# A change to a kernel

A Trainium2 kernel in raw Bass. Each change is traced through the code before it is run; then its result is given, and at the end why.

## The inputs

From the reference program:

~~~python
kernel_name = 'mk_dlrm_tower_d1_rec_r8_1dcc26'
~~~

The reference program's inputs, by name, type and shape:

~~~text
dense_ctx: float32 [512, 16]
ids: int32 [512, 32]
tbl_0: float32 [12500, 256]
tbl_1: float32 [1250, 256]
tbl_2: float32 [12500, 256]
tbl_3: float32 [1000, 256]
tbl_4: float32 [12500, 256]
tbl_5: float32 [1250, 256]
tbl_6: float32 [1250, 256]
tbl_7: float32 [1250, 256]
tbl_8: float32 [1250, 256]
tbl_9: float32 [12500, 256]
tbl_10: float32 [12500, 256]
tbl_11: float32 [1250, 256]
tbl_12: float32 [1000, 256]
tbl_13: float32 [1000, 256]
tbl_14: float32 [1250, 256]
tbl_15: float32 [1250, 256]
tbl_16: float32 [12500, 256]
tbl_17: float32 [12500, 256]
tbl_18: float32 [1250, 256]
tbl_19: float32 [1000, 256]
tbl_20: float32 [12500, 256]
tbl_21: float32 [1250, 256]
tbl_22: float32 [1250, 256]
tbl_23: float32 [1250, 256]
tbl_24: float32 [1000, 256]
tbl_25: float32 [1250, 256]
tbl_26: float32 [1250, 256]
tbl_27: float32 [1250, 256]
tbl_28: float32 [1000, 256]
tbl_29: float32 [1000, 256]
tbl_30: float32 [1000, 256]
tbl_31: float32 [1250, 256]
W_top1: float32 [512, 512]
b_top1: float32 [512]
W_top2: float32 [512, 256]
b_top2: float32 [256]
W_top3: float32 [256, 1]
~~~

## The kernel

This version passes the check below.

~~~python
from contextlib import ExitStack
import concourse.bass as bass
import numpy as np
from concourse import mybir
F32 = mybir.dt.float32
I32 = mybir.dt.int32
ALU = mybir.AluOpType
ACT = mybir.ActivationFunctionType
P = 128
B = 512
F = 32
D = 256
KD = D // P
CTX = 16
H1, H2 = 512, 256
KH1, KH2 = H1 // P, H2 // P
J = P // F
TILES = B // J
UNIT = 8
UNITS = TILES // UNIT
GRAM_PAIRS = TILES // 2
RING = 8
XT_RING = 8
S = F // 2
Q = 4
MM = S // Q
N = 128
WARM = 14
FIRST = 4
BATCHES = 4
BT = TILES // BATCHES
HOT = (1, 2)
LAST = BATCHES - 1
HOT_ROWS = (1000, 1000, 1000, 1250)
HF = len(HOT_ROWS)
HOT_FIELD = F - HF
CHUNKS = [-(-r // P) for r in HOT_ROWS]
CHUNK_AT = [sum(CHUNKS[:f]) for f in range(HF)]
MOST = max(CHUNKS)
def chunk_rows(f, c):
    return min(P, HOT_ROWS[f] - P * c)
A = 4
GATHERS = HOT_FIELD // A
PAIR = [p for b in range(BATCHES)
        for p in ([(b, v, i) for v in range(2) for i in range(GATHERS)] if b in HOT
                  else [(b, t) for t in range(BT // 2)])]
PAIRS = len(PAIR)
LAST_PAIR = PAIRS - 1
PLAIN = [p for p in range(PAIRS) if PAIR[p][0] not in HOT]
def gram_of(p):
    b, t = PAIR[p]
    return BT // 2 * b + t
def pairs_before(q):
    b, t = divmod(q, BT // 2)
    return PAIR.index((b, t // UNIT, GATHERS - 1) if b in HOT else (b, t)) + 1
GRAMS = []
for step in range(PAIRS):
    at = sum(map(len, GRAMS))
    due = [q for q in range(at, GRAM_PAIRS) if pairs_before(q) <= step]
    GRAMS.append(due[:2] if len(due) >= UNIT or (len(due) > 1 and PAIR[step][0] not in HOT) else due[:1])
STEP = {q: step for step in range(PAIRS) for q in GRAMS[step]}
ENDED = [[q // 4 for q in GRAMS[step] if q % 4 == 3] for step in range(PAIRS)]
TURN = []
for b in range(LAST):
    step = STEP[BT // 2 * b + BT // 2 - 1] + 2
    while max(map(len, GRAMS[step:step + 4])) > 1:
        step += 1
    TURN.append(step)
SHARE = 22
HOT_FROM = 6
def passes(step):
    layers = [{4: 16, 5: 4}.get(step - t, 10 if 0 <= step - t < 4 else 0) for t in TURN]
    return 4 + 8 * len(GRAMS[step]) + sum(layers)
HOT_LIST = [(HF * h + f, k, c) for h in range(len(HOT)) for f in range(HF) for k in range(KD) for c in range(CHUNKS[f])]
HOTS, at = [], 0
for step in range(PAIRS):
    many = max(0, (SHARE - passes(step)) // 2) if step >= HOT_FROM else 0
    HOTS.append(HOT_LIST[at:at + many])
    at += len(HOTS[-1])
HOT_BEGINS = {f: min(s for s in range(PAIRS) if any(x[0] == f for x in HOTS[s])) for f in range(HF * len(HOT))}
HOT_ENDS = {f: max(s for s in range(PAIRS) if any(x[0] == f for x in HOTS[s])) for f in range(HF * len(HOT))}
LAST_UNIT = UNITS - 1
CELLS = [(j, q) for j in range(J) for q in range(Q)]
DVE_CELLS, ACT_CELLS = CELLS[:9], CELLS[9:]
LAST_CELLS = [CELLS[:7], CELLS[7:13], CELLS[13:]]
LANE = np.arange(F)[:, None]
SLOT = np.arange(S)[None, :]
TAKES_UPPER = np.where(LANE < S, LANE >= SLOT, LANE - S < SLOT)
def samples(batch):
    return slice(batch * N, (batch + 1) * N)
def dlrm_tower(nc, table, ids, eye, takes_upper, ctx_t, w1z, w1c, b1, w2, b2, w3, y):
    with ExitStack() as stack:
        def sbuf(name, shape, dt=F32):
            return stack.enter_context(nc.sbuf_tensor(name, shape, dt))
        def psum(name, shape):
            return stack.enter_context(nc.psum_tensor(name, shape, F32))
        def sem(name):
            return stack.enter_context(nc.semaphore(name))
        ids_sb = sbuf("ids_sb", [P, B // J + 1], I32)
        row_number = sbuf("row_number", [P, B // J], I32)
        rows = sbuf("rows", [P, RING, D])
        identity = sbuf("identity", [P, P])
        b1_sb = sbuf("b1_sb", [P, KH1])
        b2_sb = sbuf("b2_sb", [P, KH2])
        w3_sb = sbuf("w3_sb", [P, KH2])
        upper_sb = sbuf("upper_sb", [P, UNIT, S], I32)
        row_number_t = sbuf("row_number_t", [P, len(HOT), F], I32)
        hot_number = sbuf("hot_number", [P, len(HOT), J, GATHERS], I32)
        ids_bc = sbuf("ids_bc", [P, J, HF, B // J + 1], I32)
        table_row = sbuf("table_row", [P, MOST], I32)
        hot_table = sbuf("hot_table", [P, sum(CHUNKS), D])
        one_hot = sbuf("one_hot", [P, 2, MOST, J, F])
        hot_xt = sbuf("hot_xt", [P, len(HOT), J, KD, F, F])
        xt = sbuf("xt", [P, XT_RING, 2, KD, P])
        slots = sbuf("slots", [P, 2, UNIT, F])
        z = sbuf("z", [P, MM, B])
        ctx_sb = sbuf("ctx_sb", [P, B])
        w1c_sb = sbuf("w1c_sb", [P, H1])
        w1z_sb = sbuf("w1z_sb", [P, MM, H1])
        w2_sb = sbuf("w2_sb", [P, KH1, H2])
        h1_sb = sbuf("h1_sb", [P, KH1, N])
        h2_sb = sbuf("h2_sb", [P, KH2, N])
        y_sb = sbuf("y_sb", [1, B])
        xt_ps = [psum(f"xt_ps{i}", [P, 2, KD, P]) for i in range(2)]
        gram_ps = [psum(f"gram_ps{i}", [P, UNIT, J, F]) for i in range(2)]
        mlp_ps = psum("mlp_ps", [P, 4, N])
        hot_ps = psum("hot_ps", [P, 2, J, KD, F])
        ids_loaded = sem("ids_loaded")
        identity_loaded = sem("identity_loaded")
        upper_loaded = sem("upper_loaded")
        ctx_loaded = sem("ctx_loaded")
        ctx_cleared = sem("ctx_cleared")
        w1_loaded = sem("w1_loaded")
        b1_loaded = sem("b1_loaded")
        b2_loaded = sem("b2_loaded")
        w3_loaded = sem("w3_loaded")
        w2_loaded = sem("w2_loaded")
        ids_bc_loaded = sem("ids_bc_loaded")
        hot_loaded = [sem(f"hot_table{f}_loaded") for f in range(HF)]
        table_rows = sem("table_rows")
        one_hot_ready = sem("one_hot_ready")
        hot_done = sem("hot_fields_done")
        hot_copied = sem("hot_field_pairs_copied")
        turned = sem("row_numbers_turned")
        hot_numbered = sem("hot_numbered")
        numbered = sem("numbered")
        rows_landed = [sem(f"rows_landed{i}") for i in range(RING)]
        transposed = sem("pairs_transposed")
        xt_ready = [sem("xt_even_ready"), sem("xt_odd_ready")]
        last_xt_ready = [sem("xt_126_ready"), sem("xt_127_ready")]
        gram_ready = sem("gram_pairs_ready")
        blocks_ready = sem("blocks_ready")
        last_blocks_ready = sem("last_blocks_ready")
        slots_ready = sem("slots_ready")
        z_dve = sem("z_dve")
        z_act = sem("z_act")
        z_pool = sem("z_pool")
        h1_done = sem("h1_done")
        h1_ready = sem("h1_ready")
        h2_done = sem("h2_done")
        h2_ready = sem("h2_ready")
        y_done = sem("y_done")
        y_ready = sem("y_ready")
        y_stored = sem("y_stored")
        def h1_ps(batch, n):
            if batch == LAST and n < 2:
                return xt_ps[n][:, 0, 0, :]
            if batch == LAST:
                return gram_ps[0][:, UNIT // 2 * (n - 2)].rearrange("p j f -> p (j f)")
            return mlp_ps[:, n % 2, :]
        def tile_ps(n):
            if n == 2 * PAIRS - 1:
                return hot_ps[:, 0].rearrange("p j k f -> p (j k f)").rearrange("p (k s) -> p k s", k=KD)
            return xt_ps[n // 2 % 2][:, n % 2]
        def product_ps(t):
            if t >= TILES - 2:
                return mlp_ps[:, t % 2, :]
            return gram_ps[t // UNIT % 2][:, t % UNIT].rearrange("p j f -> p (j f)")
        def h2_ps(batch, n):
            if batch == LAST and n == 1:
                return hot_ps[:, 0].rearrange("p j k f -> p (j k f)")[:, 0:N]
            return mlp_ps[:, 2 + n, :]
        def y_ps(batch):
            return mlp_ps[0:1, 0, :]
        def hot_place(pair):
            h, f = divmod(2 * pair, HF)
            return hot_xt[:, h, :, :, :, HOT_FIELD + f:HOT_FIELD + f + 2].rearrange("p j k s f -> p f (j k) s")
        block = stack.enter_context(nc.Block())
        @block.sync
        def _(sp):
            sp.dma_start(ids_sb[:], ids).then_inc(ids_loaded, 16)
            sp.dma_start(identity[:], eye).then_inc(identity_loaded, 16)
            def load_table(f):
                at = table.shape[0] - sum(HOT_ROWS[f:])
                full = HOT_ROWS[f] // P
                held = hot_table[:, CHUNK_AT[f]:CHUNK_AT[f + 1] if f + 1 < HF else sum(CHUNKS), :]
                sp.dma_start(held[:, 0:full, :], table[at:at + P * full, :].rearrange("(c p) d -> p c d", p=P)
                             ).then_inc(hot_loaded[f], 16)
                sp.dma_start(held[0:chunk_rows(f, full), full, :], table[at + P * full:at + HOT_ROWS[f], :]
                             ).then_inc(hot_loaded[f], 16)
            sp.wait_ge(transposed, 1)
            sp.dma_start(upper_sb[:], takes_upper).then_inc(upper_loaded, 16)
            sp.dma_start(ids_bc[:], ids.rearrange("(j f) t -> j f t", f=F)[None, :, HOT_FIELD:F, :]
                         .broadcast_to(ids_bc.shape)).then_inc(ids_bc_loaded, 16)
            load_table(0)
            sp.wait_ge(transposed, 3)
            load_table(1)
            sp.wait_ge(ctx_cleared, 1)
            sp.dma_start(ctx_sb[0:CTX, :], ctx_t).then_inc(ctx_loaded, 16)
            sp.dma_start(w1c_sb[0:CTX, :], w1c).then_inc(ctx_loaded, 16)
            sp.wait_ge(transposed, 6)
            load_table(2)
            sp.dma_start(w1z_sb[:], w1z).then_inc(w1_loaded, 16)
            sp.wait_ge(transposed, 9)
            load_table(3)
            sp.dma_start(b1_sb[:], b1).then_inc(b1_loaded, 16)
            sp.dma_start(w2_sb[:], w2.rearrange("(k p) n -> p k n", p=P)).then_inc(w2_loaded, 16)
            sp.dma_start(b2_sb[:], b2).then_inc(b2_loaded, 16)
            sp.dma_start(w3_sb[:], w3).then_inc(w3_loaded, 16)
            sp.wait_ge(y_ready, LAST + 1)
            sp.dma_start(y.rearrange("b o -> o b"), y_sb[:]).then_inc(y_stored, 16)
            sp.wait_ge(y_stored, 16)
        def spread(engine, copy, cells, done, u):
            engine.wait_ge(slots_ready, u + 1 if u < LAST_UNIT else u + 2)
            b, v = divmod(u, BT // UNIT)
            for j, q in cells:
                held = slots[F * j:F * j + F, u % 2, :, 0:S].rearrange("p g (m q) -> p m g q", q=Q)
                if b in HOT:
                    to = z[F * q:F * q + F, :, samples(b)].rearrange("p m (g j v) -> p m g j v", j=J, v=J)[:, :, :, j, v]
                else:
                    to = z[F * q:F * q + F].rearrange("p m (g j) -> p m g j", j=J)[:, :, UNIT * u:UNIT * (u + 1), j]
                last = copy(to, held[:, :, :, q])
            last.then_inc(done, 1)
        @block.gpsimd
        def _(pool):
            nc.gpsimd.iota(table_row[:], [[P, MOST]], base=0, channel_multiplier=1).then_inc(table_rows, 1)
            def gather(n, numbers):
                nc.gpsimd.indirect_dma_start(
                    rows[:, n % RING, :], None, table, bass.IndirectOffsetOnAxis(ap=numbers, axis=0),
                ).then_inc(rows_landed[n % RING], 16)
            for p in range(PAIRS):
                if p in (0, FIRST // 2):
                    pool.wait_ge(numbered, 1 if p == 0 else 2)
                if p >= RING // 2:
                    pool.wait_ge(transposed, p - RING // 2 + 1)
                b = PAIR[p][0]
                if b in HOT:
                    pool.wait_ge(hot_numbered, 1)
                for n in range(2):
                    if b in HOT:
                        v, i = PAIR[p][1:]
                        gather(2 * p + n, hot_number[:, HOT.index(b), 2 * v + n, i:i + 1])
                    else:
                        t = BT * b + 2 * PAIR[p][1] + n
                        gather(2 * p + n, row_number[:, t:t + 1])
            pool.wait_ge(transposed, PAIRS + 1)
            spread(pool, nc.gpsimd.tensor_copy, CELLS, z_pool, LAST_UNIT - 1)
            spread(pool, nc.gpsimd.tensor_copy, LAST_CELLS[2], z_pool, LAST_UNIT)
        def copy_pair(engine, copy, p):
            engine.wait_ge(transposed, p + 1)
            if PAIR[p][0] in HOT:
                b, v, i = PAIR[p]
                to = hot_xt[:, HOT.index(b), 2 * v:2 * v + 2, :, :, A * i:A * (i + 1)].rearrange("p j k s a -> p (j k) a s")
                held = xt_ps[p % 2][:].rearrange("p n k (a s) -> p (n k) a s", a=A)
                copy(to, held).then_inc(xt_ready[p % 2], 1)
                return
            place = PLAIN.index(p)
            if place >= XT_RING:
                engine.wait_ge(gram_ready, gram_of(PLAIN[place - XT_RING]) + 1)
            copy(xt[:, place % XT_RING], xt_ps[p % 2][:]).then_inc(xt_ready[p % 2], 1)
        LAST_PLACE = len(PLAIN) - 1
        def copy_last(engine, copy, i):
            engine.wait_ge(gram_ready, gram_of(PLAIN[LAST_PLACE - XT_RING]) + 1)
            engine.wait_ge(transposed, LAST_PAIR + 1 + i)
            copy(xt[:, LAST_PLACE % XT_RING, i], tile_ps(2 * LAST_PAIR + i)).then_inc(last_xt_ready[i], 1)
        def take_blocks(engine, copy, quadrants, u, tiles, pairs, done):
            engine.wait_ge(gram_ready, pairs)
            if u >= 2:
                engine.wait_ge(z_dve, u - 1)
                engine.wait_ge(z_act, u - 1)
            for j in quadrants:
                held = gram_ps[u % 2][F * j:F * j + F, tiles, j, :]
                if pairs == GRAM_PAIRS:
                    held = mlp_ps[F * j:F * j + F, 0:2, :].rearrange("p g (j f) -> p g j f", j=J)[:, :, j, :]
                last = copy(slots[F * j:F * j + F, u % 2, tiles, :], held)
            last.then_inc(done, 1)
        ALL, FIRST_SIX, LAST_TWO = slice(0, UNIT), slice(0, UNIT - 2), slice(UNIT - 2, UNIT)
        @block.vector
        def _(dve):
            def take_upper(u, tiles, taken, times):
                dve.wait_ge(upper_loaded, 16)
                dve.wait_ge(taken, times)
                nc.vector.copy_predicated(slots[:, u % 2, tiles, 0:S], upper_sb[:, tiles, :],
                                          slots[:, u % 2, tiles, S:F]).then_inc(slots_ready, 1)
            def relu2(batch, n):
                dve.wait_ge(b2_loaded, 16)
                dve.wait_ge(h2_done, batch * KH2 + (n + 1 if batch == LAST else KH2))
                nc.vector.tensor_scalar(h2_sb[:, n, 0:N], h2_ps(batch, n), b2_sb[:, n:n + 1], 0.0,
                                        ALU.add, ALU.max).then_inc(h2_ready, 1)
            def keep_y(batch):
                dve.wait_ge(y_done, batch + 1)
                nc.vector.tensor_copy(y_sb[0:1, samples(batch)], y_ps(batch)).then_inc(y_ready, 1)
            def unit(u):
                take_blocks(dve, nc.vector.tensor_copy, (0, 1), u, ALL, UNIT // 2 * (u + 1), blocks_ready)
                take_upper(u, ALL, blocks_ready, 2 * (u + 1))
                if u < LAST_UNIT - 1:
                    spread(dve, nc.vector.tensor_copy, DVE_CELLS, z_dve, u)
            dve.wait_ge(ids_loaded, 16)
            for tiles in (slice(0, FIRST), slice(FIRST, TILES)):
                some = ids_sb[:, tiles]
                nc.vector.tensor_tensor(row_number[:, tiles], some, ids_sb[:, TILES:TILES + 1].broadcast_to(some.shape),
                                        ALU.add).then_inc(numbered, 1)
            nc.vector.memset(ctx_sb[:], 0.0)
            nc.vector.memset(w1c_sb[:], 0.0).then_inc(ctx_cleared, 1)
            dve.wait_ge(numbered, 2)
            for h, b in enumerate(HOT):
                done = nc.vector.transpose(row_number_t[:, h, :], row_number[:, BT * b:BT * (b + 1)])
            done.then_inc(turned, 1)
            dve.wait_ge(turned, 1)
            for a in range(A):
                for j in range(J):
                    done = nc.vector.tensor_copy(hot_number[F * a:F * a + F, :, j, :],
                                                 row_number_t[F * j:F * j + F, :, a:HOT_FIELD:A])
            done.then_inc(hot_numbered, 1)
            def mark(field):
                h, f = divmod(field, HF)
                c = CHUNKS[f]
                if field == 0:
                    dve.wait_ge(ids_bc_loaded, 16)
                    dve.wait_ge(table_rows, 1)
                if field >= 2:
                    dve.wait_ge(hot_done, field - 1)
                to = one_hot[:, field % 2, 0:c]
                number = ids_bc[:, :, f, BT * HOT[h]:BT * (HOT[h] + 1)]
                nc.vector.tensor_tensor(to, number[:, None].broadcast_to(to.shape),
                                        table_row[:, 0:c, None, None].broadcast_to(to.shape),
                                        ALU.is_equal).then_inc(one_hot_ready, 1)
            for p in range(LAST_PAIR):
                if p % 2 == 0:
                    copy_pair(dve, nc.vector.tensor_copy, p)
                for u in ENDED[p]:
                    unit(u)
                for field in HOT_BEGINS:
                    if p == (HOT_ENDS[field - 2] + 1 if field >= 2 else HOT_FROM - 2):
                        mark(field)
                for batch in range(LAST):
                    if p == TURN[batch] + KH1:
                        for n in range(KH2):
                            relu2(batch, n)
                    if p == TURN[batch] + KH1 + 1:
                        keep_y(batch)
            copy_last(dve, nc.vector.tensor_copy, 1)
            take_blocks(dve, nc.vector.tensor_copy, (0, 1), LAST_UNIT, FIRST_SIX, GRAM_PAIRS - 1, blocks_ready)
            take_upper(LAST_UNIT, FIRST_SIX, blocks_ready, 2 * UNITS)
            take_blocks(dve, nc.vector.tensor_copy, (0, 1), LAST_UNIT, LAST_TWO, GRAM_PAIRS, last_blocks_ready)
            take_upper(LAST_UNIT, LAST_TWO, last_blocks_ready, 2)
            spread(dve, nc.vector.tensor_copy, LAST_CELLS[0], z_dve, LAST_UNIT)
            for n in range(KH2):
                relu2(LAST, n)
            keep_y(LAST)
        @block.scalar
        def _(act):
            def relu1(batch, n):
                act.wait_ge(b1_loaded, 16)
                act.wait_ge(h1_done, batch * KH1 + (n + 1))
                nc.scalar.activation(h1_sb[:, n, 0:N], h1_ps(batch, n), ACT.Relu,
                                     bias=b1_sb[:, n:n + 1]).then_inc(h1_ready, 1)
            def copy_hot(pair):
                act.wait_ge(hot_done, 2 * (pair + 1))
                nc.scalar.copy(hot_place(pair), hot_ps[:].rearrange("p f j k s -> p f (j k) s")).then_inc(hot_copied, 1)
            for p in range(LAST_PAIR):
                for pair in range(HF * len(HOT) // 2):
                    if p == HOT_ENDS[2 * pair + 1] + 1:
                        copy_hot(pair)
                for u in ENDED[p]:
                    take_blocks(act, nc.scalar.copy, (2, 3), u, ALL, UNIT // 2 * (u + 1), blocks_ready)
                if p % 2 == 1:
                    copy_pair(act, nc.scalar.copy, p)
                for u in ENDED[p - 1] if p else []:
                    if u < LAST_UNIT - 1:
                        spread(act, nc.scalar.copy, ACT_CELLS, z_act, u)
                for batch in range(LAST):
                    if TURN[batch] <= p < TURN[batch] + KH1:
                        relu1(batch, p - TURN[batch])
            copy_last(act, nc.scalar.copy, 0)
            take_blocks(act, nc.scalar.copy, (2, 3), LAST_UNIT, FIRST_SIX, GRAM_PAIRS - 1, blocks_ready)
            take_blocks(act, nc.scalar.copy, (2, 3), LAST_UNIT, LAST_TWO, GRAM_PAIRS, last_blocks_ready)
            spread(act, nc.scalar.copy, LAST_CELLS[1], z_act, LAST_UNIT)
            for n in range(KH1):
                relu1(LAST, n)
        @block.tensor
        def _(pe):
            def transpose(n):
                pe.wait_ge(rows_landed[n % RING], 16 * (n // RING + 1))
                for k in range(KD):
                    done = nc.tensor.transpose(tile_ps(n)[:, k, :], rows[:, n % RING, k * P:(k + 1) * P], identity[:])
                return done
            def transposes(p):
                if p >= 2:
                    pe.wait_ge(xt_ready[p % 2], p // 2)
                transpose(2 * p)
                transpose(2 * p + 1).then_inc(transposed, 1)
            def last_transposes():
                pe.wait_ge(xt_ready[1], LAST_PAIR // 2)
                transpose(2 * LAST_PAIR).then_inc(transposed, 1)
                pe.wait_ge(hot_copied, HF * len(HOT) // 2)
                transpose(2 * LAST_PAIR + 1).then_inc(transposed, 1)
            def product(t):
                b, rest = divmod(t, BT)
                for k in range(KD):
                    if b in HOT:
                        v, g = divmod(rest, UNIT)
                        x = hot_xt[:, HOT.index(b), v, k, J * g:J * (g + 1), :].rearrange("p s f -> p (s f)")
                    else:
                        x = xt[:, PLAIN.index(PAIR.index((b, rest // 2))) % XT_RING, t % 2, k, :]
                    done = nc.tensor.matmul(product_ps(t), x, x, start=(k == 0), stop=(k == KD - 1))
                return done
            def hot(field, k, c):
                h, f = divmod(field, HF)
                if k == 0 and c == 0:
                    if h == 0:
                        pe.wait_ge(hot_loaded[f], 32)
                    pe.wait_ge(one_hot_ready, field + 1)
                    if field >= 2 and field % 2 == 0:
                        pe.wait_ge(hot_copied, field // 2)
                r = chunk_rows(f, c)
                done = nc.tensor.matmul(hot_ps[:, field % 2, :, k, :], hot_table[0:r, CHUNK_AT[f] + c, k * P:(k + 1) * P],
                                        one_hot[0:r, field % 2, c], start=(c == 0), stop=(c == CHUNKS[f] - 1))
                if k == KD - 1 and c == CHUNKS[f] - 1:
                    done.then_inc(hot_done, 1)
            def gram(q):
                u = q // 4
                last = pairs_before(q) - 1
                if q // (BT // 2) in HOT:
                    if q % UNIT == 0:
                        pe.wait_ge(xt_ready[0], last // 2 + 1)
                        pe.wait_ge(xt_ready[1], (last + 1) // 2)
                        pe.wait_ge(hot_copied, HF // 2 * (HOT.index(q // (BT // 2)) + 1))
                else:
                    pe.wait_ge(xt_ready[last % 2], last // 2 + 1)
                if q % 4 == 0 and u >= 2:
                    pe.wait_ge(blocks_ready, 2 * (u - 1))
                product(2 * q)
                product(2 * q + 1).then_inc(gram_ready, 1)
            def last_gram():
                pe.wait_ge(y_ready, LAST)
                pe.wait_ge(last_xt_ready[0], 1)
                product(TILES - 2)
                pe.wait_ge(last_xt_ready[1], 1)
                product(TILES - 1).then_inc(gram_ready, 1)
            def context(batch, n):
                pe.wait_ge(ctx_loaded, 32)
                if batch and n == 0:
                    pe.wait_ge(y_ready, batch)
                nc.tensor.matmul(h1_ps(batch, n), w1c_sb[:, n * P:(n + 1) * P], ctx_sb[:, samples(batch)],
                                 start=True, stop=False)
            def z_complete(batch):
                pe.wait_ge(w1_loaded, 16)
                units = BT // UNIT * (batch + 1) - (batch == LAST)
                pe.wait_ge(z_dve, units)
                pe.wait_ge(z_act, units)
                if batch == LAST:
                    pe.wait_ge(z_pool, 2)
            def layer1(batch, n):
                for m in range(MM):
                    done = nc.tensor.matmul(h1_ps(batch, n), w1z_sb[:, m, n * P:(n + 1) * P], z[:, m, samples(batch)],
                                            start=False, stop=(m == MM - 1))
                done.then_inc(h1_done, 1)
            def layer2(batch, n, chunks):
                pe.wait_ge(w2_loaded, 16)
                for k in chunks:
                    pe.wait_ge(h1_ready, batch * KH1 + (k + 1))
                    last = nc.tensor.matmul(h2_ps(batch, n), w2_sb[:, k, n * P:(n + 1) * P],
                                            h1_sb[:, k, 0:N], start=(k == 0), stop=(k == KH1 - 1))
                    if k == KH1 - 1:
                        last.then_inc(h2_done, 1)
            def layer3(batch):
                pe.wait_ge(w3_loaded, 16)
                for k in range(KH2):
                    pe.wait_ge(h2_ready, batch * KH2 + (k + 1 if batch == LAST else KH2))
                    last = nc.tensor.matmul(y_ps(batch), w3_sb[:, k:k + 1], h2_sb[:, k, 0:N], start=(k == 0),
                                            stop=(k == KH2 - 1))
                last.then_inc(y_done, 1)
            pe.wait_ge(identity_loaded, 16)
            for p in range(LAST_PAIR):
                transposes(p)
                if p == LAST_PAIR - 1:
                    last_transposes()
                for q in GRAMS[p]:
                    gram(q)
                for batch in range(LAST):
                    n = p - TURN[batch]
                    if 0 <= n < KH1:
                        if n == 0:
                            z_complete(batch)
                        if n:
                            pe.wait_ge(h1_ready, batch * KH1 + n)
                        context(batch, n)
                        layer1(batch, n)
                    if n == KH1:
                        pe.wait_ge(h1_ready, batch * KH1 + KH1)
                        for i in range(KH2):
                            layer2(batch, i, range(KH1))
                    if n == KH1 + 1:
                        layer3(batch)
                for field, k, c in HOTS[p]:
                    hot(field, k, c)
            gram(GRAM_PAIRS - 2)
            last_gram()
            pe.wait_ge(last_xt_ready[0], 1)
            pe.wait_ge(last_xt_ready[1], 1)
            pe.wait_ge(blocks_ready, 2 * LAST_UNIT)
            for n in range(KH1):
                context(LAST, n)
            for _ in range(WARM):
                nc.tensor.transpose(hot_ps[:, 1].rearrange("p j k f -> p (j k f)")[:, 0:N], identity[:], identity[:])
            z_complete(LAST)
            layer1(LAST, 0)
            for k in range(KH1):
                if k + 1 < KH1:
                    layer1(LAST, k + 1)
                for n in range(KH2):
                    layer2(LAST, n, [k])
            layer3(LAST)
def kernel(**inputs):
    import concourse.bacc as bacc
    from concourse.bass_utils import run_bass_kernel_spmd
    tables = [np.asarray(inputs[f"tbl_{f}"]) for f in range(F)]
    first_row = np.concatenate([[0], np.cumsum([t.shape[0] for t in tables])[:-1]]).astype(np.int32)
    w1 = np.asarray(inputs["W_top1"])
    pair_row = np.zeros((F, F), np.int64)
    pair_row[np.triu_indices(F, k=1)] = np.arange(F * (F - 1) // 2)
    w1z = np.zeros((P, MM, H1), w1.dtype)
    for lane in range(F):
        for slot in range(S):
            other = slot + S * int(TAKES_UPPER[lane, slot])
            if lane != other and not (lane >= S and other == lane - S):
                w1z[F * (slot % Q) + lane, slot // Q] = w1[pair_row[min(lane, other), max(lane, other)]]
    arrays = {
        "table": np.concatenate(tables),
        "ids": np.concatenate([np.asarray(inputs["ids"]).reshape(B // J, P).T, np.tile(first_row, J)[:, None]], axis=1),
        "eye": np.eye(P, dtype=np.float32),
        "takes_upper": np.repeat(np.tile(TAKES_UPPER.astype(np.int32), (J, 1))[:, None, :], UNIT, axis=1),
        "ctx_t": np.ascontiguousarray(np.asarray(inputs["dense_ctx"]).T),
        "w1z": w1z,
        "w1c": np.ascontiguousarray(w1[F * (F - 1) // 2:]),
        "b1": np.ascontiguousarray(np.asarray(inputs["b_top1"]).reshape(KH1, P).T),
        "w2": np.asarray(inputs["W_top2"]),
        "b2": np.ascontiguousarray(np.asarray(inputs["b_top2"]).reshape(KH2, P).T),
        "w3": np.ascontiguousarray(np.asarray(inputs["W_top3"]).reshape(KH2, P).T),
    }
    nc = bacc.Bacc("TRN2", target_bir_lowering=False, num_devices=1)
    drams = [nc.dram_tensor(f"in_{name}", a.shape, mybir.dt.from_np(a.dtype), kind="ExternalInput").ap()
             for name, a in arrays.items()]
    y = nc.dram_tensor("out_y", (B, 1), F32, kind="ExternalOutput").ap()
    dlrm_tower(nc, *drams, y)
    result = run_bass_kernel_spmd(nc, [{f"in_{name}": a for name, a in arrays.items()}], core_ids=[0])
    return result.results[0]["out_y"]
~~~

## The check

Each version is built for the chip and then run in the instruction-level simulator with its race detector on. The run must end, and the outputs must be finite and agree with the reference within bounds. A version can fail by a data race, a semaphore race, a deadlock, NaN or inf, wrong values, a read of memory that it has not written, or a refusal by the build. The simulator fills memory that was never written with NaN and refuses most reads of bytes that still belong to an earlier tile.

## Change 1, to the kernel above

~~~diff
--- before.py
+++ after.py
@@ -53,29 +53,30 @@
 def pairs_before(q):
     b, t = divmod(q, BT // 2)
     return PAIR.index((b, t // UNIT, GATHERS - 1) if b in HOT else (b, t)) + 1
-GRAMS = []
+APART = 2
+RELU1, LAYER2, RELU2, LAYER3, KEEP = 4, 5, 6, 7, 8
+GRAMS, TURN = [], []
+def layer_passes(step):
+    return sum({LAYER2: 16, LAYER3: 4}.get(step - t, 10 if 0 <= step - t < 4 else 0) for t in TURN)
 for step in range(PAIRS):
     at = sum(map(len, GRAMS))
-    due = [q for q in range(at, GRAM_PAIRS) if pairs_before(q) <= step]
-    GRAMS.append(due[:2] if len(due) >= UNIT or (len(due) > 1 and PAIR[step][0] not in HOT) else due[:1])
-STEP = {q: step for step in range(PAIRS) for q in GRAMS[step]}
+    due = [q for q in range(at, GRAM_PAIRS) if pairs_before(q) + (step < PAIRS - 8) <= step]
+    most = 2 if layer_passes(step) < 10 else 1 if layer_passes(step) < 16 else 0
+    GRAMS.append(due[:most if len(due) >= UNIT or PAIR[step][0] not in HOT else min(most, 1)])
+    TURN += [step + APART for q in GRAMS[step] if q % (BT // 2) == BT // 2 - 1]
 ENDED = [[q // 4 for q in GRAMS[step] if q % 4 == 3] for step in range(PAIRS)]
-TURN = []
-for b in range(LAST):
-    step = STEP[BT // 2 * b + BT // 2 - 1] + 2
-    while max(map(len, GRAMS[step:step + 4])) > 1:
-        step += 1
-    TURN.append(step)
-SHARE = 22
+SHARE = 24
 HOT_FROM = 6
 def passes(step):
-    layers = [{4: 16, 5: 4}.get(step - t, 10 if 0 <= step - t < 4 else 0) for t in TURN]
-    return 4 + 8 * len(GRAMS[step]) + sum(layers)
+    return 4 + 8 * len(GRAMS[step]) + layer_passes(step)
 HOT_LIST = [(HF * h + f, k, c) for h in range(len(HOT)) for f in range(HF) for k in range(KD) for c in range(CHUNKS[f])]
 HOTS, at = [], 0
 for step in range(PAIRS):
     many = max(0, (SHARE - passes(step)) // 2) if step >= HOT_FROM else 0
-    HOTS.append(HOT_LIST[at:at + many])
+    if at and HOTS[-1] and HOT_LIST[at:] and HOT_LIST[at - 1][0] != HOT_LIST[at][0] and HOT_LIST[at][0] % 2 == 0:
+        many = 0
+    now = HOT_LIST[at:at + many]
+    HOTS.append([x for x in now if x[0] // 2 == now[0][0] // 2])
     at += len(HOTS[-1])
 HOT_BEGINS = {f: min(s for s in range(PAIRS) if any(x[0] == f for x in HOTS[s])) for f in range(HF * len(HOT))}
 HOT_ENDS = {f: max(s for s in range(PAIRS) if any(x[0] == f for x in HOTS[s])) for f in range(HF * len(HOT))}
@@ -163,18 +164,18 @@
         y_ready = sem("y_ready")
         y_stored = sem("y_stored")
         def h1_ps(batch, n):
-            if batch == LAST and n < 2:
-                return xt_ps[n][:, 0, 0, :]
-            if batch == LAST:
+            if batch == LAST and n == 1:
+                return xt_ps[1][:, 0, 0, :]
+            if batch == LAST and n > 1:
                 return gram_ps[0][:, UNIT // 2 * (n - 2)].rearrange("p j f -> p (j f)")
-            return mlp_ps[:, n % 2, :]
+            return mlp_ps[:, n, :]
         def tile_ps(n):
             if n == 2 * PAIRS - 1:
                 return hot_ps[:, 0].rearrange("p j k f -> p (j k f)").rearrange("p (k s) -> p k s", k=KD)
             return xt_ps[n // 2 % 2][:, n % 2]
         def product_ps(t):
             if t >= TILES - 2:
-                return mlp_ps[:, t % 2, :]
+                return xt_ps[0][:, 1, t % 2, :]
             return gram_ps[t // UNIT % 2][:, t % UNIT].rearrange("p j f -> p (j f)")
         def h2_ps(batch, n):
             if batch == LAST and n == 1:
@@ -281,7 +282,7 @@
             for j in quadrants:
                 held = gram_ps[u % 2][F * j:F * j + F, tiles, j, :]
                 if pairs == GRAM_PAIRS:
-                    held = mlp_ps[F * j:F * j + F, 0:2, :].rearrange("p g (j f) -> p g j f", j=J)[:, :, j, :]
+                    held = xt_ps[0][F * j:F * j + F, 1].rearrange("p g (j f) -> p g j f", j=J)[:, :, j, :]
                 last = copy(slots[F * j:F * j + F, u % 2, tiles, :], held)
             last.then_inc(done, 1)
         ALL, FIRST_SIX, LAST_TWO = slice(0, UNIT), slice(0, UNIT - 2), slice(UNIT - 2, UNIT)
@@ -344,12 +345,15 @@
                     if p == (HOT_ENDS[field - 2] + 1 if field >= 2 else HOT_FROM - 2):
                         mark(field)
                 for batch in range(LAST):
-                    if p == TURN[batch] + KH1:
+                    if p == TURN[batch] + RELU2:
                         for n in range(KH2):
                             relu2(batch, n)
-                    if p == TURN[batch] + KH1 + 1:
+                    if p == TURN[batch] + KEEP:
                         keep_y(batch)
             copy_last(dve, nc.vector.tensor_copy, 1)
+            for batch in range(LAST):
+                if TURN[batch] + KEEP >= LAST_PAIR:
+                    keep_y(batch)
             take_blocks(dve, nc.vector.tensor_copy, (0, 1), LAST_UNIT, FIRST_SIX, GRAM_PAIRS - 1, blocks_ready)
             take_upper(LAST_UNIT, FIRST_SIX, blocks_ready, 2 * UNITS)
             take_blocks(dve, nc.vector.tensor_copy, (0, 1), LAST_UNIT, LAST_TWO, GRAM_PAIRS, last_blocks_ready)
@@ -362,7 +366,7 @@
         def _(act):
             def relu1(batch, n):
                 act.wait_ge(b1_loaded, 16)
-                act.wait_ge(h1_done, batch * KH1 + (n + 1))
+                act.wait_ge(h1_done, batch * KH1 + (n + 1 if batch == LAST else KH1))
                 nc.scalar.activation(h1_sb[:, n, 0:N], h1_ps(batch, n), ACT.Relu,
                                      bias=b1_sb[:, n:n + 1]).then_inc(h1_ready, 1)
             def copy_hot(pair):
@@ -380,9 +384,11 @@
                     if u < LAST_UNIT - 1:
                         spread(act, nc.scalar.copy, ACT_CELLS, z_act, u)
                 for batch in range(LAST):
-                    if TURN[batch] <= p < TURN[batch] + KH1:
-                        relu1(batch, p - TURN[batch])
+                    if p == TURN[batch] + RELU1:
+                        for n in range(KH1):
+                            relu1(batch, n)
             copy_last(act, nc.scalar.copy, 0)
+            act.wait_ge(slots_ready, LAST_UNIT)
             take_blocks(act, nc.scalar.copy, (2, 3), LAST_UNIT, FIRST_SIX, GRAM_PAIRS - 1, blocks_ready)
             take_blocks(act, nc.scalar.copy, (2, 3), LAST_UNIT, LAST_TWO, GRAM_PAIRS, last_blocks_ready)
             spread(act, nc.scalar.copy, LAST_CELLS[1], z_act, LAST_UNIT)
@@ -443,7 +449,6 @@
                 product(2 * q)
                 product(2 * q + 1).then_inc(gram_ready, 1)
             def last_gram():
-                pe.wait_ge(y_ready, LAST)
                 pe.wait_ge(last_xt_ready[0], 1)
                 product(TILES - 2)
                 pe.wait_ge(last_xt_ready[1], 1)
@@ -493,19 +498,18 @@
                     if 0 <= n < KH1:
                         if n == 0:
                             z_complete(batch)
-                        if n:
-                            pe.wait_ge(h1_ready, batch * KH1 + n)
                         context(batch, n)
                         layer1(batch, n)
-                    if n == KH1:
+                    if n == LAYER2:
                         pe.wait_ge(h1_ready, batch * KH1 + KH1)
                         for i in range(KH2):
                             layer2(batch, i, range(KH1))
-                    if n == KH1 + 1:
+                    if n == LAYER3:
                         layer3(batch)
                 for field, k, c in HOTS[p]:
                     hot(field, k, c)
-            gram(GRAM_PAIRS - 2)
+            for q in range(sum(map(len, GRAMS[:LAST_PAIR])), GRAM_PAIRS - 1):
+                gram(q)
             last_gram()
             pe.wait_ge(last_xt_ready[0], 1)
             pe.wait_ge(last_xt_ready[1], 1)
~~~

### Trace

1. The diff in order.
 - Schedule: `GRAMS` and `TURN` are built together with `APART`, `layer_passes` and offsets `RELU1..KEEP`. `SHARE` becomes 24, and `HOTS` stops at each field-pair boundary.
 - `h1_ps`: batches before the last use all four columns of `mlp_ps`; the last batch's n=0 moves to `mlp_ps`.
 - `product_ps` for tiles 126 and 127 moves from `mlp_ps` to `xt_ps[0][:, 1]`, and `take_blocks` reads them there.
 - DVE: `relu2` at TURN+6, `keep_y` at TURN+8, or after the loop.
 - ACT: four `relu1` calls at TURN+4, waiting for all four `h1_done`; new `slots_ready` wait before the last unit.
 - PE: `y_ready` wait leaves `last_gram`, `h1_ready` wait between chunks leaves, layer 2 at +5, layer 3 at +7, trailing grams become a loop.

2. The gram schedule by hand. PAIR has 16+14+14+16 = 60 entries, so `LAST_PAIR` = 59. Batch 0: q is due at step q+2, so q=15 falls at 17 and TURN[0]=19. q16-23 are due at 24, where step 24 has layer cost 16 and takes none. Step 25 takes [16,17], 26-30 take 18-22, 31 takes [23,24], 32-37 take 25-30, 38 takes [31,32], so TURN[1]=40. Then 39-43 take 33-37, 44 [38,39], 45 none, 46-49 take 40-47, so TURN[2]=51. Step 50 [48,49], 51-54 take 50-53, 55 [54,55], 56 none, 57 [56,57], 58 [58,59], 59 [60,61].

3. Does anything fall outside the loops over `range(LAST_PAIR)`? `sum(map(len, GRAMS[:LAST_PAIR]))` is 60, so the trailing loop runs q=60, 61, 62 and `last_gram` runs 63. Units end at steps 5, 9, 13, 17, 27, 31, 34, 38, 41, 44, 47, 49, 52, 55, 58. Unit 14 ends at 58, inside the loop. Unit 13's ACT spread is at 56. For batch 2, relu1 is at 55, layer 2 at 56, relu2 at 57, layer 3 at 58; KEEP is 59, which the loop misses, and `if TURN[batch] + KEEP >= LAST_PAIR` catches exactly once. Batches 0 and 1 keep at 27 and 48. Every piece is emitted once.

4. The hot schedule: 136 items, pair boundaries at 32, 68, 100. Steps 6-10 take six each, 11 takes two (32), 12 none. Steps 13-17 take six, 18 takes six (68), 19 none. Steps 20-22 take five, 23 ten, 24 two, 25 two, 26 three (100), 27 none. Steps 28-30 six, 31 two, 32 and 33 six, 34 four (136). HOT_ENDS is 8, 11, 15, 18, 23, 26, 30, 34. An empty `now` never evaluates `now[0]`, as the comprehension has nothing to iterate.
 Marks occur at DVE steps 4, 4, 9, 12, 16, 19, 24, 27; PE begins fields 2-7 at 13, 15, 20, 23, 28, 30. `copy_hot` is at 12, 19, 27, 35, and fields 2, 4, 6 wait `hot_copied` at 13, 20, 28. Each producer is an earlier step. Gram 16 at 25 needs `hot_copied` 2 (step 19); gram 32 at 38 needs 4 (step 35).

5. Can one bank hold all four h1 groups? `mlp_ps` is 4*128*4 = 2048 bytes, one bank. Each `start=True` clears the bank's written bits, as the Trainium skill's PSUM page says. PE runs `context(batch, n)` then all of `layer1(batch, n)` before the next context, so group n is finished when group n+1 clears bits; data stays. No group is left open.

6. Does ACT read that bank while PE writes it? `relu1` waits `h1_done >= batch * KH1 + KH1`, so all four groups are done. Layer 2 overwrites columns 2 and 3 only after `pe.wait_ge(h1_ready, batch * KH1 + KH1)`. `relu2` waits both h2 groups; layer 3 waits both `h2_ready`; the next `context` at n=0 waits `y_ready, batch`. The removed inter-chunk wait kept `context(batch, n)` behind `relu1` of chunk n-1, which read the same bank; now no `relu1` of the batch starts before all four groups are done.

7. Last batch: `h1_ps(LAST,0)` is `mlp_ps[:,0]`, whose context waits `y_ready` 3, therefore after `keep_y(2)`. That makes the wait removed from `last_gram` unnecessary, since tiles 126 and 127 no longer touch the bank. Contexts lie in four banks: mlp, xt_ps[1], and the two banks of gram_ps[0] (index 4 begins at byte 2048). `layer2(LAST,0,[0])` clears mlp bits only after `h1_ready` 13, with h1 group 0 complete and read.

8. Is `xt_ps[0]` free for `product(126)`? Its last user is pair 58, copied by DVE. `gram(62)` has `pairs_before` 59, last 58, and waits `xt_ready[0] >= 30`; pairs 0, 2, ..., 58 are thirty. Pair 59 uses `xt_ps[1]` and `hot_ps`. Nothing later writes `xt_ps[0]`. DVE and ACT read it after `gram_ready` 64 in quadrants 0,1 and 2,3 respectively, so neither collides. The view `[F*j:..., 1]` is [32, 2, 128], right for the rearrange.

9. `blocks_ready` counting: can ACT run one unit ahead and fill a wait? For units up to 13, ACT's `spread(u)` is emitted one step after the take, and unit ends are at least two steps apart, so it precedes `take_blocks(u+1)` and waits `slots_ready` u+1. Unit 14 has no ACT spread; the new `act.wait_ge(slots_ready, LAST_UNIT)` supplies that order. Thus 30 means units 0-14 both halves, as PE requires before reusing `gram_ps[0]`.

10. Is there a cycle at the tail? PE step 58: `last_transposes` needs `xt_ready[1]` 29 (pair 57, ACT) and `hot_copied` 4 (step 35); grams 58 and 59 then release unit 14; layer 3 needs relu2 from DVE step 57, already fed by step 56. DVE then does unit 14, `copy_last`, `keep_y(2)`. ACT's new wait needs only unit 14's take_upper, fed by ACT's own take at 58. No circle. Earlier turns: z for batches 0, 1, 2 ends with ACT spreads at 18, 39, 50, before PE steps 19, 40, 51.

11. The xt ring: pair 52 reuses place 0 after gram 48 (step 50), pair 55 after gram 51 (52), pair 58 after gram 54 (55), the last after gram 55. All precede their copies.

12. No fault was found. The riskiest access is `product(126)` into `xt_ps[0]`, closed by `pe.wait_ge(xt_ready[last % 2], last // 2 + 1)` in `gram(62)`. The forecast is a pass.

Verdict before the run: it passes the check (chance of passing: 92 in 100).

### Result

The version passed the check.

## Why change 1 passed

A near version failed with a semaphore race:

~~~text
SemaphoreRace: Activation (I-1285) increments semaphore 136:blocks_ready from 30 to 31 and is not ordered after DVE (I-942)'s wait for it >= 30, which can be met by DVE (I-939) (incremented it to 30) and also by this update: on hardware the wait may pass after either.
~~~

From that version to this one:

~~~diff
--- before.py
+++ after.py
@@ -389,4 +389,5 @@
                             relu1(batch, n)
             copy_last(act, nc.scalar.copy, 0)
+            act.wait_ge(slots_ready, LAST_UNIT)
             take_blocks(act, nc.scalar.copy, (2, 3), LAST_UNIT, FIRST_SIX, GRAM_PAIRS - 1, blocks_ready)
             take_blocks(act, nc.scalar.copy, (2, 3), LAST_UNIT, LAST_TWO, GRAM_PAIRS, last_blocks_ready)
~~~

The weak place is `blocks_ready`, one count raised by DVE and ACT. DVE's wait for unit 14, `take_upper(u, ALL, blocks_ready, 2 * (u + 1))`, means 15 increments from each engine.

Unit 14 ends at step 58. There DVE runs `copy_pair` for pair 58, then `unit(14)`. `gram(62)` needs only that copy (`xt_ready[0]` >= 30), and `gram(60)` needs only `xt_ready[0]` >= 29 (pair 56) and `blocks_ready` >= 28. So ACT's first take of unit 15, which waits `gram_ready` 63, depends on nothing DVE does in unit 14. Unit 14 also has no ACT `spread`, which for earlier units waits `slots_ready`.

The near version lacks `act.wait_ge(slots_ready, LAST_UNIT)`. Its message shows ACT's increment from 30 to 31 unordered with DVE's wait for >= 30; ACT's 16th with DVE's 14 would also make 30. With the line, ACT waits for the 15th `slots_ready`, which `take_upper` raises only after that wait.

In the kernel before the change only `gram(GRAM_PAIRS - 2)` and `last_gram` trailed the loop. Gram 59 therefore fell at step 57 or earlier, so DVE's copy of pair 58 followed unit 14 and carried the order to `gram(62)`.

The message supplies the rule: an increment that a wait does not count on, but that could meet it in place of one it does, must be ordered after that wait or after the increments that the wait counts on.

The trace in hindsight. The forecast was right. Step 9 decided it: unit 14 has no ACT spread, and the `slots_ready` wait supplies the order. It left unsaid that pair 58's copy now precedes unit 14 on DVE, which is why the line became necessary. The recounted gram steps, unit ends, hot counts 32, 68, 100, 136 and waits 29 and 30 agree with the code. Step 12 ranked `product(126)` as riskiest; the near run shows the `blocks_ready` count was the place that broke. The pass settles the doubts about the tail and the moved PSUM outputs for the simulator only; chip behaviour is not run.

To carry over. When a schedule change moves a unit's end past the last copy that fed later work, check whether one engine can raise a shared two-engine count again, ordered neither after the other's wait on that count nor after the increments that the wait counts on.
